# A change to a kernel

A Trainium2 kernel in raw Bass. Each change is traced through the code before it is run; then its result is given, and at the end why.

## The inputs

From the reference program:

~~~python
kernel_name = 'mk_adaln_d1_jaxref_r8_86e2e6'
~~~

The reference program's inputs, by name, type and shape:

~~~text
L0_attn_x: float32 [8, 256, 128]
L0_attn_time_decay: float32 [128]
L0_attn_time_first: float32 [128]
L0_attn_time_shift: float32 [1, 1, 128]
L0_attn_Wk: float32 [128, 128]
L0_attn_Wv: float32 [128, 128]
L0_attn_Wr: float32 [128, 128]
L0_attn_Wck: float32 [128, 512]
L0_attn_Wcv: float32 [512, 128]
L0_attn_Wcr: float32 [128, 128]
L0_attn_ln1_g: float32 [128]
L0_attn_ln1_b: float32 [128]
L0_attn_ln2_g: float32 [128]
L0_attn_ln2_b: float32 [128]
L0_ffn_w_gate: float32 [128, 8]
L0_ffn_w1: float32 [8, 128, 256]
L0_ffn_w3: float32 [8, 128, 256]
L0_ffn_w2: float32 [8, 256, 128]
L0_c: float32 [8, 128]
L0_wmod: float32 [128, 768]
~~~

## The kernel

This version passes the check below. Parts that the changes do not touch are left out, as marked.

~~~python
from contextlib import ExitStack
from itertools import chain
import concourse.bass as bass
from concourse import mybir
F32 = mybir.dt.float32
I32 = mybir.dt.int32
U32 = mybir.dt.uint32
ALU = mybir.AluOpType
ACT = mybir.ActivationFunctionType
AX_X = mybir.AxisListType.X
RMAX = bass.bass_isa.ReduceOp.max
P = 128
LN_EPS = 1e-5
# ... lines 14 to 19 stand in the diff
    def __init__(self, sem, names):
        self.sem, self.per = sem, len(names)
        self.at = {n: i + 1 for i, n in enumerate(names)}
        self.now = 0
    def value(self, group, name):
        return group * self.per + self.at[name]
    def step(self, name):
        assert self.at[name] == self.now % self.per + 1, name
        self.now += 1
        return 1
def first(g):
    return isinstance(g, int) and g == 0
def adaln_rwkv_moe(nc, x, time_decay, time_first, time_shift, Wk, Wv, Wr, Wck, Wcv, Wcr,
                   ln1_g, ln1_b, ln2_g, ln2_b, w_gate, w1, w3, w2, c, wmod, out):
    B, T, C = x.shape
    E, _, HID = w1.shape
    assert C == P and P % B == 0
    TS = P // B
    NT = T // TS
    GT = 2
    NG = NT // GT
    GS = GT * TS
    GN = GT * P
    N = B * T
    QT = 4
    NQ = NT // QT
    QN = QT * P
    FM = Wck.shape[1] // P
    HM = HID // P
    SLOTS = 2 * E
    LATE = 3
    FIRST_FULL = 4
    TURNS = NG + 3
    RP = 4
    with ExitStack() as ctx:
# ... lines 55 to 58 left out
        def sem(name):
            return ctx.enter_context(nc.semaphore(name))
        def steps(name, names):
            return Steps(sem(name), names)
# ... lines 63 to 65 left out
        K = sb("K", [P, N])
        V = sb("V", [P, N])
        SR = sb("SR", [P, N])
        Q = sb("Q", [P, N + B])
        YS = sb("YS", [P, N])
        H3T = sb("H3T", [P, N])
        W1 = sb("W1", [P, E, HID])
        W3 = sb("W3", [P, E, HID])
        W2 = sb("W2", [P, E, HM, C])
# ... lines 75 to 80 left out
        WG = sb("WG", [P, E])
# ... lines 82 to 91 left out
        UE = sb("UE", [P, 2])
# ... lines 93 to 106 left out
        FLAG = sb("FLAG", [P, 1], I32)
        REC = sb("REC", [P, 2, GS + 1, 6, B])
        RQ, RG, RR_, RBB, RU, RINV = range(6)
# ... lines 110 to 117 left out
        DEN = sb("DEN", [P, GS, B])
        NUM = sb("NUM", [P, GS, B])
        RDEN = sb("RDEN", [P, GS, B])
        YY = sb("YY", [P, GN])
        AA = sb("AA", [P, GS + 1, B])
        ATT = sb("ATT", [P, GN])
        X1 = sb("X1", [P, GT, C])
        X2N = sb("X2N", [P, GT, C])
        HS2 = sb("HS2", [P, B + GN])
        RRT = sb("RRT", [P, GN])
        KR = sb("KR", [P, FM * GN])
        KQ = sb("KQ", [P, FM, GN])
# ... lines 130 to 134 left out
        H3S = sb("H3S", [P, GN])
        LG = sb("LG", [P, GT, E])
# ... lines 137 to 142 left out
        WA = sb("WA", [P, 2, GT, E])
        WT = sb("WT", [P, GT, E])
        WE = sb("WE", [P, GT, E])
        SL = sb("SL", [P, 2, HM * GN])
        H3V = sb("H3V", [P, 2, GN])
        HT = sb("HT", [P, 2, HM, GN])
# ... lines 149 to 159 left out
        sT = sb("sT", [P, 9, B])
# ... lines 161 to 170 left out
        pool_const = steps("pool_const", ["zero", "ident", "rest"])
        mod_act = steps("mod_act", ["silu", "ct"])
        mod_pe = steps("mod_pe", ["ct", "first", "rest"])
        mod_dve = steps("mod_dve", ["sa", "ca", "rest", "cb", "sign", "abs", "size", "gate"])
        ln_dve = steps("ln_dve", [(n, i) for n in ("st", "ag") for i in range(QT)] + ["eps"]
                       + [(n, i) for n in ("scaled", "h") for i in range(QT)])
        ln2_dve = steps("ln2_dve", [(n, i) for n in ("st", "ag") for i in range(QT)] + ["eps"]
                        + [("n", i) for i in range(QT)])
        ln_pool, ln2_pool = steps("ln_pool", ["rs"]), steps("ln2_pool", ["rs"])
        ln_pe = steps("ln_pe", ["t", "k", "v", "r"])
        ln_act = steps("ln_act", ["hs", "k", "abs_k", "v", "r"])
        shift_set = sem("shift_set")
        dk_dve = steps("dk_dve", ["dk", "clip"])
        dk_pool = steps("dk_pool", ["dk", "clip"])
        kmax_dve = steps("kmax_dve", [("km", q) for q in range(NQ)] + ["wu", "um", "max", "flag"])
        u_act = steps("u_act", ["u", "iu"])
        q_act = steps("q_act", ["first"] + [("q", q) for q in range(NQ)])
        kmax_all = sem("kmax_all")
        wkv = steps("wkv", [("rb", 0), "q", ("u", 0), ("inv", 0), "carry", ("g", 0)]
# ... lines 190 to 196 stand in the diff
        a_dve = steps("a_dve", ["x1", ("st", 0), ("st", 1), ("ag", 0), ("ag", 1), "eps", ("n", 0), ("n", 1)])
        g_dve = steps("g_dve", ["t1", "xa", ("st3", 0), ("st3", 1), ("ag3", 0), ("ag3", 1), "eps3",
                                ("n3", 0), ("n3", 1), ("h3", 0), ("h3", 1),
                                "lg", ("mx", 0), ("mx", 1), ("ix", 0), ("ix", 1), "df", "ixf", "p1", "p2",
                                ("w", 0, 0), ("w", 0, 1), ("w", 1, 0), ("w", 1, 1), "wt"])
        a_pool = steps("a_pool", ["rs"])
        g_pool = steps("g_pool", ["xg", "xr", "rs3"])
        a_act = steps("a_act", ["carry", "hs2", "rr", "re0", "sq0", "re1", "sq1"])
        g_act = steps("g_act", ["h3s", "h3t", "th"])
        h_pe = steps("h_pe", list(range(E)))
# ... lines 207 to 214 stand in the diff
        slow_dve, slow_act, slow_copy = sem("slow_dve"), sem("slow_act"), sem("slow_copy")
        x_tok = x.rearrange("b (j s) c -> s b j c", s=TS)
        out_tok = out.rearrange("b (j s) c -> s b j c", s=TS)
        def row(v):
            return v.rearrange("(p o) -> p o", o=1)
        def difference_cols(q):
            return max(GN + B, q * QN - B), (q + 1) * QN - B
        def last_part(g):
            return min(NQ - 1, -(-((g + 1) * GN + 2 * B) // QN) - 1) if isinstance(g, int) else NQ - 1
        def cols(g, n=GN):
            return bass.ds(g * n, n)
        def ranks(g):
            return bass.ds(g * GT, GT)
        def groups(t):
            def group(g):
                return g if not isinstance(g, int) or 0 <= g < NG else None
            return group(t), group(t - 1), group(t - 2), group(t - 3)
        def expert(t, j):
            _, _, gate, late = groups(t)
            return (late, E - LATE + j) if j < LATE else (gate, j - LATE)
        def ahead(t, j):
            _, _, gate, _ = groups(t)
            return expert(t, j + 1) if j + 1 < E else (gate, E - LATE)
        def tile3(ap):
            return ap.rearrange("p (t b) -> p t b", b=B)
        block = ctx.enter_context(nc.Block())
        @block.sync
        def _(sp):
            for n in range(QT):
                sp.dma_start(X[:, n, :], x_tok[:, :, n, :]).then_inc(x_first, 16)
            for i, v in enumerate((row(time_decay), row(time_first), row(ln1_g), row(ln1_b), row(ln2_g), row(ln2_b),
# ... lines 246 to 252 left out
            with sp.Fori(0, NG) as g:
# ... lines 254 to 259 left out
        def _(pool):
# ... lines 261 to 264 left out
            for e in range(E):
                pool.memset(IOTA[:, e:e + 1], float(e))
            pool.memset(Q[:, N - B:], 1.0)
# ... lines 268 to 277 left out
            def differences(q):
                c0, c1 = difference_cols(q)
                pool.wait_ge(ln_act.sem, ln_act.value(q, "k"))
                pool.tensor_tensor(YS[:, c0:c1], K[:, c0:c1], K[:, c0 + B:c1 + B], ALU.subtract) \
                    .then_inc(dk_pool.sem, dk_pool.step("dk"))
                pool.wait_ge(dk_pool.sem, dk_pool.value(q, "dk"))
                pool.tensor_scalar(YS[:, c0:c1], YS[:, c0:c1], -2.0 * K_SAFE, 2.0 * K_SAFE, ALU.max, ALU.min) \
                    .then_inc(dk_pool.sem, dk_pool.step("clip"))
            deviations(0)
            for q in range(NQ):
                deviations2(q)
                if q + 1 < NQ:
# ... lines 290 to 294 left out
            differences(NQ - 1)
            def y_part(g):
                if not first(g):
                    pool.wait_ge(y_dve.sem, y_dve.value(g - 1, "y"))
                pool.wait_ge(ln_act.sem, ln_act.value(0 if first(g) else NQ - 1, "v"))
                pool.wait_ge(y_dve.sem, y_dve.value(g, "e2"))
                pool.tensor_tensor(F2V[:], F2[:], tile3(V[:, cols(g)]), ALU.mult).then_inc(y_pool.sem, y_pool.step("f2v"))
                pool.tensor_tensor(E2V[:], E2[:], tile3(V[:, cols(g)]), ALU.mult).then_inc(y_pool.sem, y_pool.step("e2v"))
                pool.wait_ge(y_dve.sem, y_dve.value(g, "eb"))
                pool.tensor_tensor(DEN[:], EB[:], E2[:], ALU.add).then_inc(y_pool.sem, y_pool.step("den"))
            def y_numerator(g):
                pool.wait_ge(y_dve.sem, y_dve.value(g, ("aa", B - 1)))
                pool.tensor_tensor(EAA[:], E1[:], AA[:, 0:GS, :], ALU.mult).then_inc(y_pool.sem, y_pool.step("ea"))
                pool.wait_ge(y_pool.sem, y_pool.value(g, "ea"))
                pool.tensor_tensor(NUM[:], EAA[:], E2V[:], ALU.add).then_inc(y_pool.sem, y_pool.step("num"))
            def hidden_half(g, e):
                if e >= 2:
                    pool.wait_ge(p_pe.sem, p_pe.value(g, e - 2))
                elif not first(g):
# ... lines 314 to 320 stand in the diff
            def a_residual(g):
                pool.wait_ge(g_dve.sem, g_dve.value(g, "xa"))
                pool.tensor_tensor(XG[:], XA[:], gate_rows(0), ALU.mult).then_inc(g_pool.sem, g_pool.step("xg"))
                pool.wait_ge(g_pool.sem, g_pool.value(g, "xg"))
                pool.tensor_tensor(X[:, ranks(g), :], XG[:], X[:, ranks(g), :], ALU.add).then_inc(g_pool.sem, g_pool.step("xr"))
# ... lines 326 to 328 left out
            def accumulate(g, e):
                pool.wait_ge(w_act.sem, w_act.value(g, (e, GT - 1)))
                if e == 1:
                    if not first(g):
# ... lines 333 to 337 left out
            def finish(g):
                pool.wait_ge(e_pool.sem, e_pool.value(g, f"a{E - 1}"))
                pool.tensor_tensor(OG[:], ACC[:], gate_rows(1), ALU.mult).then_inc(e_pool.sem, e_pool.step("og"))
                pool.wait_ge(e_pool.sem, e_pool.value(g, "og"))
                if not first(g):
                    pool.wait_ge(stored, g * (16 * GT))
                pool.tensor_tensor(OUT[:], OG[:], X[:, ranks(g), :], ALU.add).then_inc(e_pool.sem, e_pool.step("out"))
# ... lines 345 to 354 stand in the diff
                    if slot == 6 and att is not None:
                        a_ln2(att)
                    if slot % 2 == 1 and g is not None and e > 0:
                        accumulate(g, e)
                    if slot == 4 and att is not None:
                        y_numerator(att)
                    if slot == 2 * LATE and late is not None:
                        finish(late)
                    if slot == 12 and att is not None:
                        a_residual(att)
                    if slot == 15 and att is not None:
# ... lines 366 to 368 left out
            with pool.Fori(FIRST_FULL, NG) as t:
                turn(t)
            for t in range(NG, TURNS):
                turn(t)
        @block.scalar
        def _(act):
# ... lines 375 to 392 left out
            act.activation(UE[:, 0:1], u_v, ACT.Exp).then_inc(u_act.sem, u_act.step("u"))
            act.activation(UE[:, 1:2], u_v, ACT.Exp, scale=-1.0).then_inc(u_act.sem, u_act.step("iu"))
            def first_stage(q):
                act.wait_ge(ln_pe.sem, ln_pe.value(q, "t"))
                act.activation(HSh[:, bass.ds(q * QN + B, QN)], pA[:], ACT.Identity, bias=b1_v,
                                           scale=g1_v).then_inc(ln_act.sem, ln_act.step("hs"))
                act.wait_ge(ln_pe.sem, ln_pe.value(q, "k"))
                act.copy(K[:, cols(q, QN)], pH1[0][:]).then_inc(ln_act.sem, ln_act.step("k"))
                if q == 0:
                    act.wait_ge(dk_dve.sem, dk_dve.value(0, "clip"))
                    act.activation(Q[:, 0:GN + B], YS[:, 0:GN + B], ACT.Exp, bias=w_v).then_inc(q_act.sem, q_act.step("first"))
                act.activation(H3T[:, cols(q, QN)], pH1[0][:], ACT.Abs).then_inc(ln_act.sem, ln_act.step("abs_k"))
                act.wait_ge(ln_pe.sem, ln_pe.value(q, "v"))
                act.copy(V[:, cols(q, QN)], pH3[0][:]).then_inc(ln_act.sem, ln_act.step("v"))
                act.wait_ge(ln_pe.sem, ln_pe.value(q, "r"))
                act.activation(SR[:, cols(q, QN)], pH1[1][:], ACT.Tanh, scale=0.5).then_inc(ln_act.sem, ln_act.step("r"))
            def exponentials(q):
                c0, c1 = difference_cols(q)
                act.wait_ge(dk_pool.sem, dk_pool.value(q, "clip"))
                act.activation(Q[:, c0:c1], YS[:, c0:c1], ACT.Exp, bias=w_v).then_inc(q_act.sem, q_act.step(("q", q)))
            for q in range(NQ):
# ... lines 414 to 416 left out
            exponentials(NQ - 1)
            act.wait_ge(kmax_dve.sem, kmax_dve.value(0, "flag"))
            outside = act.value_load(FLAG[0:1, 0:1])
            with act.If(outside > 0):
# ... lines 421 to 425 left out
            def a_hs2(g):
                if not first(g):
                    act.wait_ge(a_pe.sem, a_pe.value(g - 1, "kk1"))
                    act.copy(HS2[:, 0:B], HS2[:, GN:GN + B]).then_inc(a_act.sem, a_act.step("carry"))
                    act.wait_ge(a_act.sem, a_act.value(g, "carry"))
                else:
                    act.activation(HS2[:, 0:B], zero[:, 0:B], ACT.Identity, bias=sh_v) \
                        .then_inc(a_act.sem, a_act.step("carry"))
                act.wait_ge(a_pe.sem, a_pe.value(g, "t_x2"))
                act.activation(HS2[:, B:B + GN], pA[:, 0:GN], ACT.Identity, bias=b2_v, scale=g2_v).then_inc(a_act.sem, a_act.step("hs2"))
            def a_mix(g, i):
                if i == 0:
                    if not first(g):
                        act.wait_ge(g_dve.sem, g_dve.value(g - 1, "t1"))
                    act.wait_ge(a_pe.sem, a_pe.value(g, "rr"))
                    act.activation(RRT[:], pA[:, 0:GN], ACT.Tanh, scale=0.5).then_inc(a_act.sem, a_act.step("rr"))
                half = slice(i * FM * GN // 2, (i + 1) * FM * GN // 2)
                act.wait_ge(a_pe.sem, a_pe.value(g, f"kk{i}"))
                act.activation(KR[:, half], (pB, pC)[i][:], ACT.Relu).then_inc(a_act.sem, a_act.step(f"re{i}"))
                act.wait_ge(a_act.sem, a_act.value(g, f"re{i}"))
                kq = KQ[:, i * FM // 2:(i + 1) * FM // 2, :].rearrange("p m n -> p (m n)")
                act.activation(kq, KR[:, half], ACT.Square).then_inc(a_act.sem, a_act.step(f"sq{i}"))
            def a_h3(g):
                act.wait_ge(g_pe.sem, g_pe.value(g, "t_h3"))
                act.copy(H3S[:], pB[:, 0:GN]).then_inc(g_act.sem, g_act.step("h3s"))
                act.copy(H3T[:, cols(g)], pB[:, 0:GN]).then_inc(g_act.sem, g_act.step("h3t"))
            def a_gate(g):
                act.wait_ge(g_dve.sem, g_dve.value(g, "df"))
# ... lines 454 to 464 stand in the diff
            def weigh(g, e):
                if e >= 2:
                    act.wait_ge(e_pool.sem, e_pool.value(g, f"a{max(e - 2, 1)}"))
                elif not first(g):
                    act.wait_ge(e_pool.sem, e_pool.value(g - 1, f"a{E - 2 + e}"))
# ... lines 470 to 475 left out
            def turn(t):
                _, att, gate, late = groups(t)
                for slot in range(SLOTS):
                    if slot == 3 and gate is not None:
                        a_h3(gate)
                    if slot == 6 and gate is not None:
                        a_gate(gate)
                    if slot == 7 and att is not None:
                        a_hs2(att)
                    g, e = expert(t, slot // 2) if slot % 2 else ahead(t, slot // 2)
                    if g is not None:
# ... lines 487 to 490 left out
                    if slot in (8, 9) and att is not None:
# ... lines 492 to 494 left out
            with act.Fori(FIRST_FULL, NG) as t:
                turn(t)
            for t in range(NG, TURNS):
                turn(t)
        @block.vector
        def _(dve):
            def wait_apart(semaphore, value):
                dve.wait_ge(semaphore, value)
                if not isinstance(value, int):
                    dve.sem_inc(passed, 1)
            def modulation():
                dve.wait_ge(mod_pe.sem, mod_pe.value(0, "first"))
# ... lines 507 to 510 left out
            def rest_of_modulation():
# ... lines 512 to 517 left out
                dve.tensor_scalar(GSG[:], gates, 0.0, 2.0, ALU.is_ge, ALU.mult).then_inc(mod_dve.sem, mod_dve.step("sign"))
                dve.scalar_tensor_tensor(GAB[:], gates, -1.0, gates, ALU.mult, ALU.max).then_inc(mod_dve.sem, mod_dve.step("abs"))
# ... lines 520 to 522 left out
                dve.scalar_tensor_tensor(GAB[:], GSG[:], -1.0, GAB[:], ALU.add, ALU.mult).then_inc(mod_dve.sem, mod_dve.step("gate"))
# ... lines 524 to 537 left out
            def stats(q):
                yield from part_stats(q, 0, lambda n: X[:, q * QT + n, :], ln_dve)
            def modulated(q):
                dve.wait_ge(ln_dve.sem, ln_dve.value(q, "eps"))
                for n in range(QT):
                    dve.scalar_tensor_tensor(XN[:, n, :], X[:, q * QT + n, :], MV[:, 0, n, 0:1], MOD[:, 1, :],
                                             ALU.subtract, ALU.mult).then_inc(ln_dve.sem, ln_dve.step(("scaled", n)))
                    yield
                dve.wait_ge(ln_pool.sem, ln_pool.value(q, "rs"))
                for n in range(QT):
                    dve.wait_ge(ln_dve.sem, ln_dve.value(q, ("scaled", n)))
                    dve.scalar_tensor_tensor(H[:, q * QT + n, :], XN[:, n, :], RS[:, 0, n:n + 1], MOD[:, 0, :],
                                             ALU.mult, ALU.add).then_inc(ln_dve.sem, ln_dve.step(("h", n)))
                    yield
                yield from part_stats(q, 1, lambda n: H[:, q * QT + n, :], ln2_dve)
            def normed(q):
                dve.wait_ge(ln2_pool.sem, ln2_pool.value(q, "rs"))
                if not first(q):
                    dve.wait_ge(ln_pe.sem, ln_pe.value(q - 1, "t"))
                for n in range(QT):
                    dve.tensor_scalar(HN[:, n, :], H[:, q * QT + n, :], MV[:, 1, n, 0:1], RS[:, 1, n:n + 1],
                                      ALU.subtract, ALU.mult).then_inc(ln2_dve.sem, ln2_dve.step(("n", n)))
                    yield
            def first_difference():
                dve.wait_ge(ln_act.sem, ln_act.value(0, "k"))
                dve.tensor_tensor(YS[:, 0:GN + B], K[:, 0:GN + B], K[:, B:GN + 2 * B], ALU.subtract) \
                    .then_inc(dk_dve.sem, dk_dve.step("dk"))
                dve.wait_ge(dk_dve.sem, dk_dve.value(0, "dk"))
                dve.tensor_scalar(YS[:, 0:GN + B], YS[:, 0:GN + B], -2.0 * K_SAFE, 2.0 * K_SAFE, ALU.max, ALU.min) \
                    .then_inc(dk_dve.sem, dk_dve.step("clip"))
            def largest_k(q):
                dve.wait_ge(ln_act.sem, ln_act.value(q, "abs_k"))
# ... lines 570 to 572 left out
            def range_check():
                dve.scalar_tensor_tensor(VA[:], VEC[:, 0:2], -1.0, VEC[:, 0:2], ALU.mult, ALU.max) \
# ... lines 575 to 577 left out
                dve.tensor_scalar(KM[:, NQ:NQ + 2], VA[:], K_SAFE / W_SAFE, None, ALU.mult) \
                    .then_inc(kmax_dve.sem, kmax_dve.step("um"))
                yield
                dve.wait_ge(kmax_dve.sem, kmax_dve.value(0, "um"))
                dve.tensor_reduce(KMM[:], KM[:], AX_X, ALU.max).then_inc(kmax_dve.sem, kmax_dve.step("max"))
                yield
            def choose_path():
# ... lines 585 to 592 stand in the diff
                yield from stats(1)
                for q in range(1, NQ):
                    yield from modulated(q)
                    if q + 1 < NQ:
                        yield from stats(q + 1)
                    yield from largest_k(q - 1)
                    yield from normed(q)
            dve.memset(REC[:, 0, 0, :, :], 0.0).then_inc(wkv_start.sem, wkv_start.step("z"))
            dve.memset(AA[:, 0, :], 0.0).then_inc(wkv_start.sem, wkv_start.step("aa"))
            dve.wait_ge(wkv_start.sem, wkv_start.value(0, "z"))
            dve.memset(REC[:, 0, 0, RG, :], 1.0).then_inc(wkv_start.sem, wkv_start.step("g"))
            dve.memset(REC[:, 0, 0, RBB, :], 1.0).then_inc(wkv_start.sem, wkv_start.step("bb"))
            dve.memset(REC[:, 0, 0, RINV, :], 1e30).then_inc(wkv_start.sem, wkv_start.step("inv"))
            def wkv_steps(g, half, s0, s1, side):
                for s in range(s0, s1):
                    if s > 0 or first(g):
                        was, now = REC[:, half, s], REC[:, half, s + 1]
                    else:
                        was, now = REC[:, 1 - half, GS], REC[:, half, 1]
                    if s > 0:
                        dve.wait_ge(wkv.sem, wkv.value(g, ("g", s - 1)))
                    elif first(g):
                        dve.wait_ge(wkv_start.sem, wkv_start.value(0, "q"))
                    else:
                        dve.wait_ge(wkv.sem, wkv.value(g - 1, ("g", GS - 1)))
                    u2 = was[:, RU:RU + 1, :].broadcast_to((P, 2, B))
                    dve.scalar_tensor_tensor(now[:, RR_:RBB + 1, :], u2, 1.0, was[:, RQ:RG + 1, :],
                                             ALU.add, ALU.mult).then_inc(wkv.sem, wkv.step(("rb", s)))
                    if s == 0:
                        dve.wait_ge(q_act.sem, q_act.value(0, "first" if first(g) else ("q", last_part(g))))
                        dve.tensor_copy(REC[:, half, 1:, RQ, :], tile3(Q[:, bass.ds(g * GN + B, GN)])) \
# ... lines 624 to 627 left out
                    dve.scalar_tensor_tensor(now[:, RU, :], now[:, RR_, :], R_CAP, now[:, RBB, :],
                                             ALU.min, ALU.mult).then_inc(wkv.sem, wkv.step(("u", s)))
                    dve.reciprocal(now[:, RINV, :], now[:, RR_, :]).then_inc(wkv.sem, wkv.step(("inv", s)))
                    if s == 0:
                        last = REC[:, 0 if first(g) else 1 - half, 0 if first(g) else GS, RG:]
                        dve.tensor_copy(REC[:, half, 0, RG:], last).then_inc(wkv.sem, wkv.step("carry"))
# ... lines 634 to 636 left out
                    dve.tensor_scalar(now[:, RG, :], now[:, RINV, :], 1.0 / R_CAP, 1.0,
                                      ALU.max, ALU.min).then_inc(wkv.sem, wkv.step(("g", s)))
                    next(side, None)
            def y_records(g, half):
                before, r_inv = REC[:, half, 0:GS, RR_, :], REC[:, half, 0:GS, RINV, :]
                if first(g):
                    dve.wait_ge(u_act.sem, u_act.value(0, "iu"))
                else:
                    dve.wait_ge(y_pool.sem, y_pool.value(g - 1, "num"))
                dve.wait_ge(wkv.sem, wkv.value(g, ("g", GS - 1)))
                dve.tensor_scalar(F1[:], before, 1.0, None, ALU.min).then_inc(y_dve.sem, y_dve.step("f1"))
                yield
                dve.tensor_scalar(F2[:], r_inv, 1.0, None, ALU.min).then_inc(y_dve.sem, y_dve.step("f2"))
                yield
                dve.tensor_scalar(E1[:], before, UE[:, 1:2], 1.0, ALU.mult, ALU.min).then_inc(y_dve.sem, y_dve.step("e1"))
                yield
                dve.tensor_scalar(E2[:], r_inv, UE[:, 0:1], 1.0, ALU.mult, ALU.min).then_inc(y_dve.sem, y_dve.step("e2"))
                yield
                dve.wait_ge(y_dve.sem, y_dve.value(g, "e1"))
                dve.tensor_tensor(EB[:], E1[:], REC[:, half, 0:GS, RBB, :], ALU.mult).then_inc(y_dve.sem, y_dve.step("eb"))
                yield
            def y_scan(g):
                if first(g):
                    dve.wait_ge(wkv_start.sem, wkv_start.value(0, "aa"))
                else:
                    dve.wait_ge(y_dve.sem, y_dve.value(g - 1, "carry"))
                dve.wait_ge(y_pool.sem, y_pool.value(g, "f2v"))
                for b in range(B):
                    dve.tensor_tensor_scan(AA[:, 1:, b], F1[:, :, b], F2V[:, :, b], AA[:, 0, b:b + 1],
                                           ALU.mult, ALU.add).then_inc(y_dve.sem, y_dve.step(("aa", b)))
                    yield
            def y_reciprocal(g):
                dve.wait_ge(y_pool.sem, y_pool.value(g, "den"))
                piece = GS // RP
                for i in range(RP):
                    dve.reciprocal(RDEN[:, i * piece:(i + 1) * piece, :], DEN[:, i * piece:(i + 1) * piece, :]) \
# ... lines 673 to 691 stand in the diff
                    dve.wait_ge(a_pe.sem, a_pe.value(g - 1, "t_att"))
                dve.scalar_tensor_tensor(ATT[:], SR[:, cols(g)], 1.0, YY[:], ALU.add, ALU.mult) \
                    .then_inc(y_dve.sem, y_dve.step("att"))
                yield
            def norm(g, src, k, dve_steps, stat, aggr, eps):
# ... lines 697 to 708 left out
            def a_x1(g):
                if not first(g):
                    dve.wait_ge(g_dve.sem, g_dve.value(g - 1, "xa"))
                dve.wait_ge(a_pe.sem, a_pe.value(g, "t_att"))
                pa = pA[:, 0:GN].rearrange("p (n c) -> p n c", c=C)
                dve.scalar_tensor_tensor(X1[:], pa, 0.5, H[:, ranks(g), :], ALU.mult, ALU.add).then_inc(a_dve.sem, a_dve.step("x1"))
                yield
                wait_apart(a_dve.sem, a_dve.value(g, "x1"))
                yield from norm(g, lambda n: X1[:, n, :], 0, a_dve, "st", "ag", "eps")
            def a_x2(g):
                dve.wait_ge(a_pool.sem, a_pool.value(g, "rs"))
                for n in range(GT):
                    dve.tensor_scalar(X2N[:, n, :], X1[:, n, :], MV[:, 0, n, 0:1], RS[:, 0, n:n + 1],
                                                 ALU.subtract, ALU.mult).then_inc(a_dve.sem, a_dve.step(("n", n)))
                    yield
            def a_mixed(g):
                dve.wait_ge(a_pe.sem, a_pe.value(g, "kv"))
                dve.wait_ge(a_act.sem, a_act.value(g, "rr"))
                kv = pA[:, 0:GN].rearrange("p (n c) -> p n c", c=C)
                dve.scalar_tensor_tensor(T1[:], RRT[:].rearrange("p (n c) -> p n c", c=C), 1.0, kv,
                                                    ALU.add, ALU.mult).then_inc(g_dve.sem, g_dve.step("t1"))
                yield
                dve.wait_ge(g_dve.sem, g_dve.value(g, "t1"))
                if not first(g):
                    dve.wait_ge(g_pool.sem, g_pool.value(g - 1, "xg"))
                dve.scalar_tensor_tensor(XA[:], T1[:], 0.5, X1[:], ALU.mult, ALU.add).then_inc(g_dve.sem, g_dve.step("xa"))
                yield
            def a_stats3(g):
                wait_apart(g_pool.sem, g_pool.value(g, "xr"))
                yield from norm(g, xr(g), 1, g_dve, "st3", "ag3", "eps3")
            def a_n3(g):
                dve.wait_ge(g_dve.sem, g_dve.value(g, "eps3"))
                for n in range(GT):
                    dve.scalar_tensor_tensor(N3[:, n, :], xr(g)(n), MV[:, 1, n, 0:1], MOD[:, 4, :],
                                             ALU.subtract, ALU.mult).then_inc(g_dve.sem, g_dve.step(("n3", n)))
                    yield
            def a_h3(g):
                dve.wait_ge(g_pool.sem, g_pool.value(g, "rs3"))
                dve.wait_ge(g_dve.sem, g_dve.value(g, ("n3", GT - 1)))
                if not first(g):
                    dve.wait_ge(g_pe.sem, g_pe.value(g - 1, "t_h3"))
                for n in range(GT):
                    dve.scalar_tensor_tensor(H3[:, n, :], N3[:, n, :], RS[:, 1, n:n + 1], MOD[:, 3, :],
                                             ALU.mult, ALU.add).then_inc(g_dve.sem, g_dve.step(("h3", n)))
                    yield
            def a_top2(g):
                dve.wait_ge(g_pe.sem, g_pe.value(g, "logits"))
                dve.tensor_copy(LG[:], pC[:, 0:GT * E].rearrange("p (n e) -> p n e", e=E)).then_inc(g_dve.sem, g_dve.step("lg"))
# ... lines 757 to 770 left out
            def a_weights(g):
                dve.wait_ge(g_act.sem, g_act.value(g, "th"))
                dve.tensor_scalar(PR[:, :, 0], TH[:], 0.5, 0.5, ALU.mult, ALU.add).then_inc(g_dve.sem, g_dve.step("p1"))
                yield
                dve.tensor_scalar(PR[:, :, 1], TH[:], -0.5, 0.5, ALU.mult, ALU.add).then_inc(g_dve.sem, g_dve.step("p2"))
                yield
                dve.wait_ge(g_dve.sem, g_dve.value(g, "p2"))
                for n in range(GT):
                    for k in range(2):
                        dve.tensor_scalar(WA[:, k, n, :], IOTA[:], IXF[:, n, k:k + 1], PR[:, n, k:k + 1],
                                                     ALU.is_equal, ALU.mult).then_inc(g_dve.sem, g_dve.step(("w", n, k)))
                        yield
                dve.wait_ge(g_dve.sem, g_dve.value(g, ("w", 1, 1)))
                dve.tensor_tensor(WT[:], WA[:, 0], WA[:, 1], ALU.add).then_inc(g_dve.sem, g_dve.step("wt"))
                yield
            def weights_in(g):
                if not first(g):
                    dve.wait_ge(w_act.sem, w_act.value(g - 1, (E - 1, GT - 1)))
# ... lines 789 to 826 stand in the diff
                    if slot == 1:
                        yield from a_h3(gate)
                    if slot == 5:
                        yield from a_top2(gate)
                    if slot == 7:
                        yield from a_weights(gate)
                        yield from weights_in(gate)
            def turn(t, half):
                rec, _, _, _ = groups(t)
# ... lines 836 to 842 stand in the diff
                    else:
                        for _ in side:
                            pass
                for _ in side:
                    pass
            def general_path():
# ... lines 849 to 852 left out
                dve.memset(sBB[:], 1.0).then_inc(slow_copy, 1)
                dve.wait_ge(slow_copy, 1)
                dve.sem_clear(slow_copy)
                with dve.Fori(0, T) as t:
                    kt, vt = K[:, cols(t, B)], V[:, cols(t, B)]
                    def link(ins):
                        count[0] += 1
                        ins.then_inc(slow_dve, 1)
                        if count[0] == per:
                            wait_apart(slow_dve, t * per + count[0])
                        else:
                            dve.wait_ge(slow_dve, t * per + count[0])
                    link(dve.tensor_tensor(sM[:], sPP[:], kt, ALU.max))
                    link(dve.scalar_tensor_tensor(sP[:], kt, u_v, sPP[:], ALU.add, ALU.max))
                    link(dve.tensor_tensor(sD[:, 0], sPP[:], sP[:], ALU.subtract))
                    link(dve.scalar_tensor_tensor(sD[:, 1], kt, u_v, sP[:], ALU.add, ALU.subtract))
                    link(dve.tensor_tensor(sD[:, 2], sPP[:], sM[:], ALU.subtract))
                    link(dve.tensor_tensor(sD[:, 3], kt, sM[:], ALU.subtract))
                    link(dve.tensor_scalar(sT[:, 8], sM[:], w_v, None, ALU.add))
                    dve.wait_ge(slow_act, t * 2 + 1)
                    link(dve.tensor_tensor(sT[:, 0:2], sE[:, 0:4:2], sAA[:].rearrange("p (o b) -> p o b", o=1)
                                           .broadcast_to((P, 2, B)), ALU.mult))
                    link(dve.tensor_tensor(sT[:, 2:4], sE[:, 1:4:2], vt.rearrange("p (o b) -> p o b", o=1)
                                           .broadcast_to((P, 2, B)), ALU.mult))
                    link(dve.tensor_tensor(sT[:, 4:6], sE[:, 0:4:2], sBB[:].rearrange("p (o b) -> p o b", o=1)
                                           .broadcast_to((P, 2, B)), ALU.mult))
                    link(dve.tensor_tensor(sT[:, 0], sT[:, 0], sT[:, 2], ALU.add))
# ... lines 880 to 890 stand in the diff
                pass
            modulation()
            for _ in chain(modulated(0), normed(0)):
                pass
            rest_of_modulation()
            first_difference()
            dve.wait_ge(q_act.sem, q_act.value(0, "first"))
            dve.wait_ge(wkv_start.sem, wkv_start.value(0, "inv"))
            dve.tensor_copy(REC[:, 0, 0, RQ, :], Q[:, 0:B]).then_inc(wkv_start.sem, wkv_start.step("q"))
            side = rest_of_first_stage()
# ... lines 901 to 907 stand in the diff
                turn(pair * 2, 0)
                turn(pair * 2 + 1, 1)
            for t in range(NG, TURNS):
                turn(t, t % 2)
        @block.tensor
        def _(pe):
# ... lines 914 to 918 left out
            pe.matmul(pH3[1][:, 0:2 * C], CT[:], WMOD[:, 0:2 * C], start=True, stop=True) \
                .then_inc(mod_pe.sem, mod_pe.step("first"))
# ... lines 921 to 924 left out
            def first_stage(q):
                if not first(q):
                    pe.wait_ge(ln_act.sem, ln_act.value(q - 1, "r"))
# ... lines 928 to 931 left out
                pe.wait_ge(ln_act.sem, ln_act.value(q, "hs"))
                for w, p, name in ((WK, pH1[0], "k"), (WV, pH3[0], "v"), (WR, pH1[1], "r")):
                    pe.matmul(p[:], w[:], HSh[:, cols(q, QN)], start=True, stop=True).then_inc(ln_pe.sem, ln_pe.step(name))
            first_stage(0)
            with pe.Fori(1, NQ) as q:
# ... lines 937 to 941 left out
            pe.wait_ge(ln_act.sem, ln_act.value(NQ - 1, "r"))
# ... lines 943 to 946 left out
            def a_att(g):
                if not first(g):
                    pe.wait_ge(g_dve.sem, g_dve.value(g - 1, "t1"))
                pe.wait_ge(y_dve.sem, y_dve.value(g, "att"))
# ... lines 951 to 954 left out
            def a_mix(g):
# ... lines 956 to 959 left out
                if not first(g):
                    pe.wait_ge(g_dve.sem, g_dve.value(g - 1, "lg"))
                a_half(0)
            def a_half(i):
                for m in range(FM // 2):
                    f = i * FM // 2 + m
                    ins = pe.matmul((pB, pC)[i][:, m * GN:(m + 1) * GN], WCK[:, f * P:(f + 1) * P], HS2[:, 0:GN],
# ... lines 967 to 980 left out
            def a_logits(g):
                pe.wait_ge(g_act.sem, g_act.value(g, "h3s"))
                for n in range(GT):
                    ins = pe.matmul(pC[:, n * E:(n + 1) * E], H3S[:, n * P:(n + 1) * P], WG[:], start=True, stop=True)
                ins.then_inc(g_pe.sem, g_pe.step("logits"))
            def hidden(g, e):
# ... lines 987 to 1005 stand in the diff
                    pe.wait_ge(w_act.sem, w_act.value(g - 1, (E - 1, GT - 1)))
                for n in range(GT):
                    for m in range(HM):
                        ins = pe.matmul(pY[:, n * C:(n + 1) * C], HT[:, e % 2, m, n * P:(n + 1) * P], W2[:, e, m, :],
                                        start=(m == 0), stop=(m == HM - 1))
                ins.then_inc(p_pe.sem, p_pe.step(e))
            def turn(t):
                _, att, gate, _ = groups(t)
                for slot in range(SLOTS):
                    if slot == 4 and gate is not None:
                        a_logits(gate)
                    if slot == 7 and att is not None:
                        a_x2(att)
                    g, e = expert(t, slot // 2) if slot % 2 else ahead(t, slot // 2)
                    if g is not None:
# ... lines 1021 to 1024 left out
                    if slot == 2 and gate is not None:
                        a_h3(gate)
                    if slot == 4 and att is not None:
                        a_att(att)
                    if slot == 8 and att is not None:
                        a_mix(att)
                    if slot == 9 and att is not None:
                        a_half(1)
                    if slot == 10 and att is not None:
# ... lines 1034 to 1036 left out
            with pe.Fori(FIRST_FULL, NG) as t:
                turn(t)
            for t in range(NG, TURNS):
# ... lines 1040 to 1044 left out
def kernel(**inputs):
    import numpy as _np
    import concourse.bacc as _bacc
    from concourse import mybir as _mybir
    from concourse.bass_utils import run_bass_kernel_spmd as _run
    nc = _bacc.Bacc("TRN2", target_bir_lowering=False, num_devices=1)
    arrays, args = {}, []
    for name in _INS:
        a = _np.ascontiguousarray(inputs[name])
        arrays[f"in_{name}_dram"] = a
        args.append(nc.dram_tensor(f"in_{name}_dram", a.shape, _mybir.dt.from_np(a.dtype), kind="ExternalInput").ap())
    for i, (shape, dtype) in enumerate(_OUTS):
        dt = _mybir.dt.from_np(_np.dtype(dtype))
        args.append(nc.dram_tensor(f"out_{i}_dram", shape, dt, kind="ExternalOutput").ap())
# ... lines 1059 to 1062 left out
~~~

## The check

Each version is built for the chip and then run in the instruction-level simulator with its race detector on. The run must end, and the outputs must be finite and agree with the reference within bounds. A version can fail by a data race, a semaphore race, a deadlock, NaN or inf, wrong values, a read of memory that it has not written, or a refusal by the build. The simulator fills memory that was never written with NaN and refuses most reads of bytes that still belong to an earlier tile.

## Change 1, to the kernel above

~~~diff
--- before.py
+++ after.py
@@ -14,6 +14,7 @@
 MIN_GATE = 0.25
 PP_START = -1e38
 R_CAP = 2.0 ** 60
+NOTHING = 1e-30
 K_SAFE = 12.0
 W_SAFE = 16.0
 class Steps:
@@ -190,7 +191,7 @@
                     + [(n, s) for s in range(1, GS) for n in ("rb", "u", "inv", "g")])
         wkv_start = steps("wkv_start", ["z", "aa", "g", "bb", "inv", "q"])
         y_dve = steps("y_dve", ["f1", "f2", "e1", "e2", "eb"] + [("aa", b) for b in range(B)]
-                      + [("rden", i) for i in range(RP)] + ["carry", "y", "att"])
+                      + [("rden", i) for i in range(RP)] + ["y", "carry", "att"])
         y_pool = steps("y_pool", ["f2v", "e2v", "den", "ea", "num"])
         a_pe = steps("a_pe", ["t_att", "t_x2", "rr", "kk0", "kk1", "kv"])
         g_pe = steps("g_pe", ["t_h3", "logits"])
@@ -207,8 +208,8 @@
         p_pe = steps("p_pe", list(range(E)))
         s_act = steps("s_act", [(n, e) for e in range(E) for n in ("h3", "silu")])
         w_act = steps("w_act", [(e, n) for e in range(E) for n in range(GT)])
-        m_dve = steps("m_dve", list(range(E)))
-        m_pool = steps("m_pool", list(range(E)))
+        m_first = steps("m_first", list(range(E)))
+        m_second = steps("m_second", list(range(E)))
         we_dve = steps("we_dve", ["we"])
         e_pool = steps("e_pool", [f"a{e}" for e in range(1, E)] + ["og", "out"])
         passed = sem("passed")
@@ -314,7 +315,7 @@
                     pool.wait_ge(p_pe.sem, p_pe.value(g - 1, E - 2 + e))
                 pool.wait_ge(s_act.sem, s_act.value(g, ("silu", e)))
                 pool.tensor_tensor(HT[:, e % 2, 1, :], SL[:, e % 2, GN:], H3V[:, e % 2, :], ALU.mult) \
-                    .then_inc(m_pool.sem, m_pool.step(e))
+                    .then_inc(m_second.sem, m_second.step(e))
             def a_ln2(g):
                 pool.wait_ge(a_dve.sem, a_dve.value(g, "eps"))
                 pool.tensor_tensor(RS[:, 0, 0:GT], VE[:, 0, 0:GT], NHALF[:, 0:GT], ALU.pow).then_inc(a_pool.sem, a_pool.step("rs"))
@@ -345,10 +346,10 @@
             def gate_rows(k):
                 return GAB[:, k:k + 1, :].broadcast_to((P, GT, C))
             def turn(t):
-                _, att, gate, late = groups(t)
+                rec, att, gate, late = groups(t)
                 for slot in range(SLOTS):
                     g, e = expert(t, slot // 2)
-                    if slot % 2 == 0 and g is not None:
+                    if slot % 2 == 0 and g is not None and rec is not None:
                         hidden_half(g, e)
                     if slot == 0 and att is not None:
                         y_part(att)
@@ -454,11 +455,11 @@
                 act.activation(TH[:], DF[:], ACT.Tanh, scale=0.5).then_inc(g_act.sem, g_act.step("th"))
             def silu(g, e):
                 if e >= 2:
-                    act.wait_ge(m_dve.sem, m_dve.value(g, e - 2))
-                    act.wait_ge(m_pool.sem, m_pool.value(g, e - 2))
+                    act.wait_ge(m_first.sem, m_first.value(g, e - 2))
+                    act.wait_ge(m_second.sem, m_second.value(g, e - 2))
                 elif not first(g):
-                    act.wait_ge(m_dve.sem, m_dve.value(g - 1, E - 2 + e))
-                    act.wait_ge(m_pool.sem, m_pool.value(g - 1, E - 2 + e))
+                    act.wait_ge(m_first.sem, m_first.value(g - 1, E - 2 + e))
+                    act.wait_ge(m_second.sem, m_second.value(g - 1, E - 2 + e))
                 act.wait_ge(h_pe.sem, h_pe.value(g, e))
                 act.copy(H3V[:, e % 2, :], pH3[e % 2][:, GN:]).then_inc(s_act.sem, s_act.step(("h3", e)))
                 act.activation(SL[:, e % 2], pH1[e % 2][:], ACT.Silu).then_inc(s_act.sem, s_act.step(("silu", e)))
@@ -585,8 +586,10 @@
                 dve.wait_ge(kmax_all, 1)
                 dve.tensor_scalar(FLAG[:], KMA[:], K_SAFE, None, ALU.is_gt).then_inc(kmax_dve.sem, kmax_dve.step("flag"))
                 dve.wait_ge(kmax_dve.sem, kmax_dve.value(0, "flag"))
-                outside.append(dve.value_load(FLAG[0:1, 0:1]))
-                with dve.If(outside[0] > 0):
+                outside = dve.value_load(FLAG[0:1, 0:1])
+                dve.wait_ge(ln_act.sem, ln_act.value(NQ - 1, "v"))
+                dve.wait_ge(q_act.sem, q_act.value(0, ("q", NQ - 1)))
+                with dve.If(outside > 0):
                     general_path()
             def rest_of_first_stage():
                 dve.wait_ge(x_rest, 16 * (NT - QT))
@@ -673,19 +676,15 @@
                         .then_inc(y_dve.sem, y_dve.step(("rden", i)))
                     yield
             def y_att(g):
-                dve.wait_ge(y_pool.sem, y_pool.value(g, "ea"))
-                dve.tensor_copy(AA[:, 0, :], AA[:, GS, :]).then_inc(y_dve.sem, y_dve.step("carry"))
-                yield
                 if not first(g):
                     dve.wait_ge(y_dve.sem, y_dve.value(g - 1, "att"))
                 dve.wait_ge(y_dve.sem, y_dve.value(g, ("rden", RP - 1)))
                 dve.wait_ge(y_pool.sem, y_pool.value(g, "num"))
                 dve.tensor_tensor(tile3(YY[:]), NUM[:], RDEN[:], ALU.mult).then_inc(y_dve.sem, y_dve.step("y"))
                 yield
-                wait_apart(y_dve.sem, y_dve.value(g, "y"))
-                with dve.If(outside[0] > 0):
-                    dve.tensor_copy(YY[:], YS[:, cols(g)]).then_inc(slow_copy, 1)
-                    wait_apart(slow_copy, g + 1)
+                dve.tensor_copy(AA[:, 0, :], AA[:, GS, :]).then_inc(y_dve.sem, y_dve.step("carry"))
+                yield
+                dve.wait_ge(y_dve.sem, y_dve.value(g, "y"))
                 if first(g):
                     dve.wait_ge(ln_act.sem, ln_act.value(0, "r"))
                 else:
@@ -789,38 +788,42 @@
                 dve.wait_ge(g_dve.sem, g_dve.value(g, "wt"))
                 dve.tensor_copy(WE[:], WT[:]).then_inc(we_dve.sem, we_dve.step("we"))
                 yield
-            def hidden_half(g, e):
+            def hidden_half(g, e, both):
                 if e >= 2:
                     dve.wait_ge(p_pe.sem, p_pe.value(g, e - 2))
                 elif not first(g):
                     dve.wait_ge(p_pe.sem, p_pe.value(g - 1, E - 2 + e))
                 dve.wait_ge(s_act.sem, s_act.value(g, ("silu", e)))
                 dve.tensor_tensor(HT[:, e % 2, 0, :], SL[:, e % 2, 0:GN], pH3[e % 2][:, 0:GN], ALU.mult) \
-                    .then_inc(m_dve.sem, m_dve.step(e))
-                yield
+                    .then_inc(m_first.sem, m_first.step(e))
+                yield
+                if both:
+                    dve.tensor_tensor(HT[:, e % 2, 1, :], SL[:, e % 2, GN:], H3V[:, e % 2, :], ALU.mult) \
+                        .then_inc(m_second.sem, m_second.step(e))
+                    yield
             def side_work(t, half, slot):
                 _, att, gate, _ = groups(t)
                 if att is not None:
-                    if slot == 0:
-                        yield from y_records(att, 1 - half)
                     if first(att) and slot == 1:
                         yield from largest_k(NQ - 1)
                         yield from range_check()
-                    if slot == 2:
+                    if first(att) and slot == 3:
+                        choose_path()
+                    if slot == (3 if first(att) else 0):
+                        yield from y_records(att, 1 - half)
+                    if slot == (4 if first(att) else 2):
                         yield from y_scan(att)
-                    if slot == 3:
+                    if slot == (5 if first(att) else 3):
                         yield from y_reciprocal(att)
-                    if slot == 4:
-                        if first(att):
-                            choose_path()
+                    if slot == (7 if first(att) else 4):
                         yield from y_att(att)
-                    if slot == 5:
+                    if slot == (9 if first(att) else 5):
                         yield from a_x1(att)
-                    if slot == 7:
+                    if slot == (11 if first(att) else 7):
                         yield from a_x2(att)
-                    if slot == 12:
+                    if slot == (15 if first(att) else 12):
                         yield from a_mixed(att)
-                    if slot == 14:
+                    if slot == (15 if first(att) else 14):
                         yield from a_stats3(att)
                         yield from a_n3(att)
                 if gate is not None:
@@ -836,7 +839,7 @@
                 side = iter(())
                 for slot in range(SLOTS):
                     g, e = expert(t, slot // 2)
-                    urgent = hidden_half(g, e) if slot % 2 == 0 and g is not None else ()
+                    urgent = hidden_half(g, e, rec is None) if slot % 2 == 0 and g is not None else ()
                     side = chain(urgent, side, side_work(t, half, slot))
                     if rec is not None:
                         wkv_steps(rec, half, slot * GS // SLOTS, (slot + 1) * GS // SLOTS, side)
@@ -880,11 +883,19 @@
                     link(dve.tensor_tensor(sAA[:], sT[:, 1], sT[:, 3], ALU.add))
                     link(dve.tensor_tensor(sT[:, 6], sT[:, 4], sE[:, 1], ALU.add))
                     link(dve.reciprocal(sT[:, 7], sT[:, 6]))
-                    link(dve.tensor_tensor(YS[:, cols(t, B)], sT[:, 0], sT[:, 7], ALU.mult))
+                    link(dve.tensor_tensor(vt, sT[:, 0], sT[:, 7], ALU.mult))
                     link(dve.tensor_tensor(sBB[:], sT[:, 5], sE[:, 3], ALU.add))
                     dve.wait_ge(slow_act, t * 2 + 2)
                     link(dve.tensor_tensor(sPP[:], sT[:, 8], sL[:], ALU.add))
                     assert count[0] == per
+                dve.memset(REC[:], NOTHING).then_inc(slow_copy, 1)
+                dve.memset(Q[:], NOTHING).then_inc(slow_copy, 1)
+                dve.memset(UE[:], 1.0).then_inc(slow_copy, 1)
+                dve.wait_ge(slow_copy, 3)
+                for field, value in ((RG, 1.0), (RBB, 1.0), (RINV, 1.0 / NOTHING)):
+                    for half in range(2):
+                        dve.memset(REC[:, half, :, field, :], value).then_inc(slow_copy, 1)
+                dve.wait_ge(slow_copy, 9)
             dve.wait_ge(pool_const.sem, pool_const.value(0, "rest"))
             dve.wait_ge(x_first, 16 * QT)
             for _ in stats(0):
@@ -901,7 +912,6 @@
             wkv_steps(0, 0, 0, GS, side)
             for _ in side:
                 pass
-            outside = []
             for t in range(1, FIRST_FULL):
                 turn(t, t % 2)
             with dve.Fori(FIRST_FULL // 2, NG // 2) as pair:
@@ -987,19 +997,19 @@
                 if e == 0:
                     pe.wait_ge(g_act.sem, g_act.value(g, "h3t"))
                 if e >= 2:
-                    pe.wait_ge(m_dve.sem, m_dve.value(g, e - 2))
-                    pe.wait_ge(m_pool.sem, m_pool.value(g, e - 2))
+                    pe.wait_ge(m_first.sem, m_first.value(g, e - 2))
+                    pe.wait_ge(m_second.sem, m_second.value(g, e - 2))
                 elif not first(g):
-                    pe.wait_ge(m_dve.sem, m_dve.value(g - 1, E - 2 + e))
-                    pe.wait_ge(m_pool.sem, m_pool.value(g - 1, E - 2 + e))
+                    pe.wait_ge(m_first.sem, m_first.value(g - 1, E - 2 + e))
+                    pe.wait_ge(m_second.sem, m_second.value(g - 1, E - 2 + e))
                 for w, p in ((W1, pH1[e % 2]), (W3, pH3[e % 2])):
                     for m in range(HM):
                         ins = pe.matmul(p[:, m * GN:(m + 1) * GN], w[:, e, m * P:(m + 1) * P], H3T[:, cols(g)],
                                         start=True, stop=True)
                 ins.then_inc(h_pe.sem, h_pe.step(e))
             def project(g, e):
-                pe.wait_ge(m_dve.sem, m_dve.value(g, e))
-                pe.wait_ge(m_pool.sem, m_pool.value(g, e))
+                pe.wait_ge(m_first.sem, m_first.value(g, e))
+                pe.wait_ge(m_second.sem, m_second.value(g, e))
                 if e >= 1:
                     pe.wait_ge(w_act.sem, w_act.value(g, (e - 1, GT - 1)))
                 elif not first(g):
~~~

### Trace

1. The diff, hunk by hunk.
 - Adds `NOTHING = 1e-30`.
 - `y_dve`: `y` now precedes `carry`.
 - `m_dve`/`m_pool` become `m_first`/`m_second`.
 - Pool `hidden_half` increments `m_second`, and Pool's turn calls it only when `rec is not None`.
 - ACT `silu` waits on the new names.
 - `choose_path`: local `outside`, plus waits on `ln_act` "v" and `q_act` ("q", NQ-1).
 - `y_att`: `carry` moves after `y`. The `ea` wait, the per-group If and its `slow_copy` go.
 - DVE `hidden_half` gains `both`, writing HT half 1 from SL and H3V.
 - `side_work`: first-group slots become 3, 3, 4, 5, 7, 9, 11, 15, 15.
 - `general_path` writes V, then resets REC, Q and UE.
 - `outside = []` goes.
 - PE `hidden`/`project` wait on the new names.

2. `y_dve` order. `Steps.step` asserts trace order. The code emits rden 0..3, y, carry, att, which matches the list. `carry` writes AA[:,0] while Pool's `EAA = E1*AA[:,0:GS]` reads it. The `ea` wait is gone, but y first waits for `y_pool` "num", which Pool issues only after waiting for "ea", so that read has ended. AA[:,GS] comes from scans that Pool awaited through `("aa", B-1)`. The next `y_scan` waits for "carry". Closed.

3. Does the earlier "y" count hurt `y_part(g)`, which waits for y of g-1 before rewriting F2V, E2V and DEN? F2V is read by the scans and DEN by the rden steps, both ahead of y on DVE. E2V is read by Pool's NUM, which y awaited. That holds.

4. The If removed from `y_att` had `wait_apart` calls. What remains is `wait_ge(y)` and one wait on `ln_act` or `a_pe`, then the ATT operation. `a_mixed` already stacks two such waits. YY is rewritten only after att of g-1. SR for g >= 1 is covered: PE waited for `ln_act` (NQ-1,"r") before `a_att`, and DVE waits on `a_pe`. Fine.

5. Can the new place of `choose_path` deadlock? In turn 1, Pool's first act is `y_part(0)`, waiting for `e2`. DVE now makes `e2` only after `kmax_all`. The line that raises `kmax_all` is not printed. By line count, Pool's turn holds only printed calls plus 366-368, which must fit slot 15's body and the loop over the early turns. `y_part` and `y_numerator` are printed whole, so the all-reduce is not behind `y_part` in any visible place. The new wait on `q_act` (NQ-1) depends on Pool `differences(NQ-1)`, issued before `y_part`, and ACT issues `exponentials(NQ-1)` before it waits for "flag". No cycle appears.

6. First turn order: range_check in slot 1, choose_path 3, records 3, scan 4, reciprocal 5, att 7, x1 9, x2 11, mixed 15, stats3 15. `chain(urgent, side, side_work)` keeps this sequence. Pool's att work (y_part, numerator, ln2, residual, ln3) follows the same dependence order. In turn 1 gate and late are None, so no expert work is blocked.

7. General path, if taken. `slow_copy` counts 3 after the clear, then 3 + 6 = 9, as awaited. REC RR_ = 1e-30 gives F1 = 1e-30, E2 = 1 and DEN about 1. NUM is about V and y is V. RINV 1e30 gives RG = min(max(1e30, 2^-60), 1) = 1. V is rewritten before `y_part(0)` can read it, since `e2` follows. The values are sound. Part of that path is unprinted.

8. `m_second` at trace time. With SLOTS 16, E = 8. Pool emits t=2: e 0..4; t=3: 5,6,7,0..4; the loop: 5,6,7,0..4. That is 21 steps, and 21 % 8 = 5. DVE traces after Pool and begins at t = NG with (NG-3, e=5): `at[5]` = 6 = 5+1. The assertion passes. Operands: SL and H3V are SBUF, as is HT, all from partition 0, legal on DVE.

9. `m_second` at run time changes its incrementing engine between (g=NG-3, e=4) and (g, e=5). Is Pool's increment for e=4 ordered before DVE's for e=5? Pool issues e=4 in turn NG-1, slot 14 (j=7). DVE issues e=5 at turn NG, slot 0, as `urgent`, ahead of everything else in that turn.
 DVE waits there for `p_pe.value(g, 3)` and `s_act` ("silu", 5).
 - `p_pe` (g,3): PE `project(g,3)` waited for `m_second` (g,3) only.
 - silu 5: ACT waits for `m_second` (g, e-2 = 3) and `h_pe` (g,5). PE `hidden(g,5)` waits for `m_second` (g,3) too. It is the `ahead` work of slot 14, before `project(g,4)` in slot 15 (the calls themselves are unprinted, but `ahead` is chosen on even slots).
 None names e=4.

10. Could another wait supply the order? DVE's last work in turn NG-1 is `a_stats3`, waiting for `g_pool` "xr", which Pool issues in slot 12, before slot 14. `a_n3` waits for DVE's own eps3. "rs3", issued after Pool's e=4, is awaited by DVE only in `a_h3`, slot 1 of turn NG, after the urgent half. ACT's preceding `weigh(g,3)` needs `a2`, from Pool slot 11. Lines 697-708 of `norm` are left out, and nothing printed there gives an edge. DVE and Pool are independent queues; the Trainium skill's big-picture page says engines run in parallel and synchronise only through semaphores.

11. Consequence. Before the handover `m_second` is v = value(g,3). If Pool's e=4 multiply is slow, DVE's e=5 increment can make v+1. `project(g,4)` waits for exactly v+1, so DVE's increment can meet it while HT[:,0,1,:] is unwritten. The same value can be met by two unordered increments. Afterwards DVE alone increments. `m_first` has one engine throughout and is clean.

12. Weighing: the reordering, the operands and the slots close. The handover of `m_second` from Pool to DVE lacks an ordering edge on the printed lines. Usual timing would put Pool first, so values may well come out right, but a detector judging by ordering should report it. The forecast is a semaphore race at turn NG. The doubt is whether the detector or an unseen wait covers this single handover.

Verdict before the run: it fails with a semaphore race (chance of passing: 30 in 100).

### Result

The version failed with a semaphore race.

~~~text
SemaphoreRace: DVE (I-4198) increments semaphore 147:m_second from 45 to 46 and is not ordered after PE (I-4957)'s wait for it >= 45, which can be met by Pool (I-470) (incremented it to 45) and also by this update: on hardware the wait may pass after either.
~~~

## Trying a fix

Steps 9 to 11 found it. The message's 45 is `m_second.value(5, 4)`, Pool's last increment, awaited by `project(5, 4)` on PE; 46 is DVE's `m_second.step(5)` at turn NG, set off by `if both:`. DVE must observe 45 before its first increment, and each later one must follow its predecessor.

~~~diff
--- before.py
+++ after.py
@@ -799,4 +799,5 @@
                 yield
                 if both:
+                    dve.wait_ge(m_second.sem, m_second.value(g, e) - 1)
                     dve.tensor_tensor(HT[:, e % 2, 1, :], SL[:, e % 2, GN:], H3V[:, e % 2, :], ALU.mult) \
                         .then_inc(m_second.sem, m_second.step(e))
~~~

DVE's increment to 46 now follows Pool's increment to 45, so it is ordered after every increment that PE's wait counts, which suffices. Pool's multiply for (5, 4) belongs to turn NG-1 and needs nothing DVE issues in turn NG, so no cycle appears. Later waits name DVE's own previous increment and are satisfiable. The remaining risk is a fault hidden behind this one, in the drain turns, in the moved first-group slots or in unprinted lines. Chance of passing: 87 in 100.

The patched version passed the check.

The run confirms that the added wait removes the reported race and that the drain turns end with right values; the patched version was not run on a chip. The patch cures the fault. DVE gives up any overlap of its first second-half product with Pool's (5,4). Its later waits name only DVE's own previous increments, which are already in one engine's order. That PE's wait is `project(5, 4)` is likely only: `hidden(5, 6)` asks for 45 too.

## Why change 1 failed

An increment that a wait did not count is safe when it is ordered after that wait, or after the increments that the wait counted. The message shows the first half of the rule; the second is how counting waits work, and the passing run agrees. Before the change, `m_pool` was incremented by Pool alone and `m_dve` by DVE alone, so each count grew in one engine's order.

A chip could be harmed: engines run in parallel and are synchronised only through semaphores, as the Trainium skill's big-picture page states, so the matmul could read stale HT.

The trace in hindsight. The forecast before the first run was right. Steps 9 to 11 decided it, and their finding holds.

Step 10 is false where it says "`weigh(g,3)` needs `a2`, from Pool slot 11". `a{max(e - 2, 1)}` at e=3 gives a1, and `accumulate(g, 1)` sits in slot 9. Both slots precede slot 14, so the finding stands.

Step 5 rested on left-out lines for where `kmax_all` is raised, step 9 for the `ahead` calls, and step 10 for `norm` and the place of "rs3". The failing run settles the doubt about an unseen ordering wait. The patched version passed with every moved first-group slot in place.

To carry over. When a change moves the later increments of a counting semaphore from one engine to another, check that the new engine's first increment is ordered after the old engine's last one, or after every wait for that value; otherwise add a wait that supplies this order, or give the new engine its own semaphore.
